# A change to a kernel

A Trainium2 kernel in raw Bass. Each change is traced through the code before it is run; then its result is given, and at the end why.

## The inputs

From the reference program:

~~~python
kernel_name = 'mk_xattn_ffn_d1_seqx_r8_4f8848'
~~~

The reference program's inputs, by name, type and shape:

~~~text
x: float32 [4, 256, 256]
ctx_1024: float32 [4, 256, 128]
L0_xattn_in_proj_w: float32 [256, 128]
L0_xattn_conv_w: float32 [256, 4]
L0_xattn_conv_b: float32 [256]
L0_xattn_x_proj_w: float32 [40, 256]
L0_xattn_dt_proj_w: float32 [256, 8]
L0_xattn_dt_proj_b: float32 [256]
L0_xattn_A_log: float32 [256, 16]
L0_xattn_D: float32 [256]
L0_ffn_sw1: float32 [2, 256, 176]
L0_ffn_sb1: float32 [2, 176]
L0_ffn_sw2: float32 [2, 176, 256]
L0_ffn_sb2: float32 [2, 256]
L0_ffn_rw1: float32 [32, 256, 176]
L0_ffn_rb1: float32 [32, 176]
L0_ffn_rw2: float32 [32, 176, 256]
L0_ffn_rb2: float32 [32, 256]
L0_ffn_router_w: float32 [256, 32]
L0_ffn_router_b: float32 [32]
~~~

## The kernel

This version passes the check below. Parts that the changes do not touch are left out, as marked.

~~~python
from contextlib import ExitStack
import concourse.bass as bass
from concourse import mybir
F32 = mybir.dt.float32
F32R = mybir.dt.float32r
BF16 = mybir.dt.bfloat16
ALU = mybir.AluOpType
ACT = mybir.ActivationFunctionType
AX = mybir.AxisListType
P = 128
B, L, DX = 4, 256, 256
DC_IN = 128
KD = DX // P
NS, DR, KC = 16, 8, 4
NR, NSH, HID, TOPK = 32, 2, 176, 6
NT_S = -(-NSH * HID // P)
NT_R = NR * HID // P
NT = NT_S + NT_R
PAIRS = [[0, 1], [2]] + [[t, t + 1] for t in range(NT_S, NT, 2)]
NP = len(PAIRS)
NPR = NT_R // 2
NC = NS // 2
GROW = 16
GEXP = P // GROW
NG = NR // GEXP
NPART = HID // GROW
NBC = 2 * NS
NXA = NBC + DR
EPS = 1e-5
LOWEST = -3.0e38
HUGE = 3.0e38
WCH = 4
NW = -(-NT // WCH)
WRING = 4
BRING = 4
PAR = {}
# ... lines 37 to 41 left out
NPAR = _at
NPAR_EARLY = PAR["cb"][1]
ZB = 4
SKEW = 3
RING = 6
B2_AT = 4
SINGLE0 = NP - NPR
BURING = 4
UNITS = [(("bu", _c, _k), max(2 * _c + _k - 1, 0)) for _c in range(NC) for _k in range(KD)]
for _c in range(NC):
# ... lines 52 to 55 left out
ZGATE = [("stats", 2), ("rs1", 3), ("nb1", 4), ("zz", 5), ("ez1", 6), ("ez2", 7), ("ez3", 8), ("zmul", 10)]
BACK = [("yfold", 16), ("x1", 17), ("mean", 18), ("centre", 19), ("sq", 19), ("var", 20), ("r2", 20), ("norm", 20), ("logits", 21),
        ("xh", 21), ("xl", 21), ("top", 21), ("ex", 22), ("gates", 22), ("turn", 23)]
THIS = UNITS + ZGATE + BACK
NEXT = [("xin", 14), ("cv0", 15), (("taps", 1, KC), 16), ("econv", 17), ("uclip", 17), ("usig", 18), ("u", 19), ("xall", 20),
        ("dtl", 21), ("dt", 21), ("sp", 22), ("over", 22), ("delta", 23)]
BEHIND = ("mean", "logits", "xall", "dt", "turn")
HEAD = [(("warm", None, 11), 0), ("xin", 0), ("cv0", 0), (("taps", 1, KC), 0), (("warm", "conv_done", 6), 0), ("econv", 0), ("uclip", 0),
        (("warm", "uclip_done", 6), 0), ("usig", 0), ("w1h", 0), ("w1l", 0), (("warm", "usig_done", 4), 0), ("u", 0), ("stats", 0), ("xall", 0),
        ("dtl", 0), ("w1h", 0), ("w1l", 0), ("dt", 0), ("sp", 0), ("over", 0), ("rs1", 0), ("w1h", 0), ("delta", 0), ("nb1", 0)]
HEAD += [(("bu", 0, _k), 0) for _k in range(KD)]
for _c in range(NC):
    HEAD += [(("decay", _c, _k), 0) for _k in range(KD)]
    HEAD += [(("bu", _c + 1, _k), 0) for _k in range(KD)] if _c + 1 < NC else []
    HEAD += [("w1l", 0)] if _c in (1, 3, 5, 6, 7) else []
    HEAD += [(n, 0) for n in ((), (), ("zz",), ("ez1",), ("ez2",), ("ez3",), (), ())[_c]]
    HEAD += [("w1h", 0)] if _c in (1, 2, 4, 5) else []
    HEAD += [("xin", 1), ("cv0", 1)] if _c == NC - 1 else []
    for _k in range(KD):
        HEAD += [(("scan", _c, _k), 0), (("prod", _c, _k), 0)]
    HEAD += [(("sum", _c - 1), 0)] if _c else []
HEAD += [("w1h", 0), ("w1l", 0), (("warm", None, 12), 0), (("sum", NC - 1), 0), ("w1h", 0), ("w1l", 0), ("w1h", 0), ("w1l", 0),
         (("warm", None, 14), 0), ("w1h", 0), ("zmul", 0), ("x1", 0), ("mean", 0), (("warm", None, 8), 0), (("taps", 1, 2), 1),
         ("centre", 0), ("sq", 0), ("w1l", 0), (("taps", 2, KC), 1), ("var", 0), ("w1h", 0), ("w1l", 0), ("r2", 0), ("econv", 1),
         (("warm", None, 24), 0), ("norm", 0), ("uclip", 1), ("xh", 0), ("logits", 0), ("usig", 1), ("xl", 0), ("top", 0),
         ("ex", 0), ("u", 1), ("gates", 0)]
OPEN = [[("xall", 1), ("dtl", 1)],
        [("dt", 1), ("sp", 1), ("over", 1), ("delta", 1)],
        [("spread", 0), ("turn", 0)] +
        [(n, 1) for n in (("bu", 0, 0), ("decay", 0, 0), ("bu", 0, 1), ("decay", 0, 1), ("bu", 1, 0), ("scan", 0, 0), ("prod", 0, 0),
                          ("decay", 1, 0), ("bu", 1, 1), ("scan", 0, 1), ("prod", 0, 1), ("decay", 1, 1), ("scan", 1, 0),
                          ("prod", 1, 0), ("fold", 1, 0), "stats")]]
SPLIT = []
BIG = 2.0 ** 63
def xattn_ffn_kernel(nc: bass.Bass, xT_d, xr_d, ctx_d, par_d, small_d, w1_d, w2_d, bc_d, gates_d, out_d):
    ctx = ExitStack()
    with ctx:
        def sb(name, shape, dt=F32):
            return ctx.enter_context(nc.sbuf_tensor(name, shape, dt))
        def ps(name, shape, dt=F32):
            return ctx.enter_context(nc.psum_tensor(name, shape, dt))
        def sem(name):
            return ctx.enter_context(nc.semaphore(name))
# ... lines 99 to 102 left out
        w1h = sb("w1h", [P, NT, KD * P], F32R)
        w1l = sb("w1l", [P, NT, KD * P], F32R)
        w2 = sb("w2", [P, RING, 2, DX])
        with nc.sbuf_tensor("bt", [P, BRING, 2, L], F32) as bt, nc.sbuf_tensor("ct", [P, BRING, 2, L], F32) as ct:
# ... lines 107 to 109 left out
        gt = sb("gt", [P, NG, L])
        stage = sb("stage", [P, WRING, WCH * KD * P])
        def pv(name):
            return par[:, PAR[name][0]:PAR[name][1]]
        win, cb, dtb, dd, rb, b1, ident = (pv(n) for n in ("win", "cb", "dtb", "dd", "rb", "b1", "ident"))
        xall = pv("xall").rearrange("p (k m) -> p k m", k=KD)
# ... lines 116 to 118 left out
        b2x = small[:]
# ... lines 120 to 128 left out
        cv = sb("cv", [P, KD, L])
# ... lines 130 to 132 left out
        delta = sb("delta", [P, KD, L])
        du = sb("du", [P, KD, L])
        sz = sb("sz", [P, KD, L])
# ... lines 136 to 138 left out
        x1 = sb("x1", [P, 2, KD, L])
        dtl = xd[NBC:NXA, :]
        sp, ez = e1, cv
        y = pr[:, :, 0:L]
        xs, sq = ya[:, :, L:2 * L], y
        wide = ya[:, :, 0:L]
        r2, n1, n2 = pr[:, 0, L:2 * L], pr[:, 1, L:2 * L], pr[:, 0, 0:L]
        xh = sb("xh", [P, 2, KD, L], F32R)
        xl = sb("xl", [P, 2, KD, L], F32R)
# ... lines 148 to 152 left out
        ex = sb("ex", [P, 2, NR])
# ... lines 154 to 158 left out
        gT = sb("gT", [NR + NSH, L])
# ... lines 160 to 163 left out
        acc = ps("acc", [P, KD, L])
        dA = [ps(f"dA{k}", [P, 2, L]) for k in range(KD)]
        xdt, xc = dA
        misc = ps("misc", [P, 2, L])
# ... lines 168 to 172 left out
        ld_c = [sem(f"ld_c_{i}") for i in range(BRING)]
        ld_w2 = [sem(f"ld_w2_{i}") for i in range(RING)]
        ld_g = [sem(f"ld_g_{i}") for i in range(2)]
        w1h_done, w1l_done = sem("w1h_done"), sem("w1l_done")
        dve_front_step, dve_z_step, dve_back_step, dve_router_step = (sem(n) for n in ("dve_front_step", "dve_z_step",
                                                                                        "dve_back_step",
                                                                                        "dve_router_step"))
        act_front_step, act_z_step = sem("act_front_step"), sem("act_z_step")
        aexp_done, aneg_done, const_done = sem("aexp_done"), sem("aneg_done"), sem("const_done")
        names = ["xin_done", "conv_done", "econv_done", "u_done", "xall_done", "dtl_done", "bc_spilled", "dt_done", "abs_done", "wide_done", "spread_done",
                 "v_done", "sp_done", "delta_done", "zz_done", "ez_done", "zmul_done", "bu_done", "da_ready",
                 "scan_done", "prod_done", "y_folded", "x1_done", "xs_done", "mean_done", "sq_done", "xc_done", "var_done", "r2_done",
                 "xh_done", "xl_done", "logits_done", "nm_done", "ex_done", "g34_done", "turned", "gates_done",
                 "z_ready", "relu_done", "hg_done", "ot_done", "stored", "spilled", "lnvar_done", "aggr_done", "rs1_done", "nb1_done",
                 "cv0_done", "y_added", "uclip_done", "usig_done", "hh_done", "hl_done", "w2h_done", "w2l_done",
                 "l2_done", "ones_done"]
        S = {n: sem(n) for n in names}
        block = ctx.enter_context(nc.Block())
        def wait_w2(eng, b, p):
            eng.wait_ge(ld_w2[p % RING], b * (16 * NP // RING) + 16 * (p // RING + 1))
        def wait_bc(eng, ld, b, c):
            eng.wait_ge(ld[c % BRING], b * (16 * NC // BRING) + 16 * (c // BRING + 1))
        def flat(t):
            return t[:, :, :].rearrange("p a b -> p (a b)")
        class Steps:
            def __init__(self, eng, s, per):
                self.eng, self.s, self.n, self.per, self.base = eng, s, per, per, 0
            def start(self, b):
                assert self.n == self.per, self.n
                self.n, self.base = 0, b * self.per
            def did(self, ins):
                ins.then_inc(self.s, 1)
                self.n += 1
            def wait(self):
                self.eng.wait_ge(self.s, self.base + self.n)
            def then(self, ins):
                self.did(ins)
                self.wait()
        def run(eng, pair, step):
            def beside(b, p, this=True, later=True):
                return ([(n, b + 1) for n, at in THIS if this and at == p] +
                        [(n, b + 2) for n, at in NEXT if later and at == p])
            for name, b in HEAD:
                step(name, b)
            for p in range(SKEW):
                pair(0, p, OPEN[p])
            with eng.Fori(0, B - 2) as i:
                for p in range(SKEW, NP):
                    pair(i, p, beside(i, p))
                for p in range(SKEW):
                    pair(i + 1, p, beside(i + 1, p))
            for p in range(SKEW, NP):
                pair(B - 2, p, beside(B - 2, p, later=False))
            for p in range(SKEW):
                pair(B - 1, p, [])
            for p in range(SKEW, NP):
                pair(B - 1, p, [])
        def before(b, p, d):
            return (b, p - d) if p >= d else (b - 1, p - d + NP)
        def exists(b, p, d):
            return not (type(b) is int and b == 0 and p < d)
        def split(b, p):
            return p in SPLIT or (type(b) is int and b == B - 1)
        def nth_split(b, p):
            return b * len(SPLIT) + sum(split(b, q) for q in range(p + 1))
        def first(b):
            return type(b) is int and b == 0
        def xin(b):
            return z[ZB - 1] if type(b) is int and b == 1 else misc
        def newton(b):
            return (z[1][:, 0, :], z[2][:, 0, :]) if first(b) else (n1, n2)
        def products(b, c):
            return (pr, ya)[c % 2] if first(b) else (pr if c else ya)
        @block.sync
        def _(eng):
# ... lines 248 to 252 left out
            for b in range(2):
                eng.dma_start(x1[:, b], xT_d[:, :, b, :]).then_inc(ld_xT, 16)
            def load_w1(i):
                a, e = i * WCH, min(NT, (i + 1) * WCH)
                if i >= WRING:
                    eng.wait_ge(w1l_done, i - WRING + 1)
                eng.dma_start(stage[:, i % WRING, 0:(e - a) * KD * P].rearrange("p (t m) -> p t m", m=KD * P),
                              w1_d[:, a:e, :]).then_inc(ld_w1[i % WRING], 16)
            def spill_bc(b):
                eng.wait_ge(S["dtl_done"], b + 1)
                eng.dma_start(bc_d[b % 2], xd[0:NBC, :]).then_inc(S["bc_spilled"], 16)
            def load_bc(b, c):
                if b * NC + c >= BRING:
                    eng.wait_ge(S["prod_done"], (b * NC + c - BRING + 1) * KD)
                else:
                    eng.wait_ge(S["bc_spilled"], 16)
                if c == 0:
                    eng.wait_ge(S["bc_spilled"], 16 * b + 16)
                for row, dst, ld in ((2 * c, bt, ld_b), (NS + 2 * c, ct, ld_c)):
                    eng.dma_start(dst[:, c % BRING], bc_d[b % 2, row:row + 2, :].rearrange(
                        "(o n) l -> o n l", o=1).broadcast_to([P, 2, L])).then_inc(ld[c % BRING], 16)
            def load_w2(p):
                t, n = PAIRS[p][0], len(PAIRS[p])
                eng.dma_start(w2[:, p % RING, 0:n, :], w2_d[:, t:t + n, :]).then_inc(ld_w2[p % RING], 16)
            def load_xr(b):
                eng.dma_start(xr[:, b % 2], xr_d[:, b]).then_inc(ld_xr, 16)
            def store(b):
                eng.wait_ge(S["ot_done"], b + 2)
                eng.dma_start(out_d[:, :, b, :], x1[:, b % 2]).then_inc(S["stored"], 16)
            def next_w2(b, p):
                eng.wait_ge(S["l2_done"], b * NP + p + 1)
                load_w2((p + RING) % NP)
            def load_gates(b, half):
                for g in (2 * half, 2 * half + 1):
                    eng.dma_start(gt[:, g, :], gates_d[b % 2, g * GEXP:(g + 1) * GEXP, :].rearrange(
                        "(e o) l -> e o l", o=1).broadcast_to([GEXP, GROW, L])).then_inc(ld_g[half], 16)
# ... lines 289 to 313 left out
            for b in range(B):
                eng.wait_ge(S["gates_done"], b + 1)
                eng.dma_start(gates_d[b % 2], gT[0:NR, :]).then_inc(S["spilled"], 16)
                eng.wait_ge(S["spilled"], 16 * b + 16)
                if b:
                    eng.wait_ge(S["hg_done"], (b - 1) * NP + SINGLE0 + NPART)
                    load_gates(b, 0)
                    eng.wait_ge(S["hg_done"], b * NP)
                load_gates(b, 1)
                for p in range(NP):
# ... lines 324 to 335 left out
                    if p == SKEW + 4 and 0 < b < B - 1:
                        eng.wait_ge(S["stored"], 16 * b + 16)
                        eng.dma_start(x1[:, (b + 1) % 2], xT_d[:, :, b + 1, :]).then_inc(ld_xT, 16)
                    if p == 8 and b + 2 < B:
                        eng.wait_ge(S["zz_done"], b + 1)
                        load_xr(b + 2)
                    if p == 6 and b == 0:
                        eng.wait_ge(S["xin_done"], 2)
                        for f in range(2, B):
                            eng.dma_start(ctxT[:, f % 2], ctx_d[:, f]).then_inc(ld_ctx, 16)
                    if p >= SKEW:
                        if b < B - 1 or p - SKEW < NP - RING:
                            next_w2(b, p - SKEW)
                    elif b:
                        next_w2(b - 1, p - SKEW + NP)
            store(B - 1)
            eng.wait_ge(S["stored"], 16 * (B + 1))
        @block.tensor
        def _(pe):
            def sum_states(c):
                for k in range(KD):
                    for j in range(2):
                        if j == 0:
                            pe.wait_ge(S["prod_done"], c * KD + k + 1)
                        mm = pe.matmul(acc[:, k, :], ident, (pr, ya)[c % 2][:, k, j * L:(j + 1) * L],
                                       start=c + k + j == 0, stop=c == NC - 1 and j == 1, skip_group_check=True)
                mm.then_inc(S["y_added"], 1)
            def step(name, b):
                if name[0] == "sum":
# ... lines 365 to 371 left out
                elif name == "xin":
                    if first(b):
                        pe.wait_ge(ld_early, 32)
                    else:
                        pe.wait_ge(ld_ctx, 16 * b)
                        if not (type(b) is int and b == 1):
                            pe.wait_ge(S["gates_done"], b - 1)
                            pe.wait_ge(S["zmul_done"], b)
                    for k in range(KD):
                        mm = pe.matmul(xin(b)[:, k, :], win[:, k * P:(k + 1) * P], ctxT[:, b % 2, :], start=True, stop=True)
                    mm.then_inc(S["xin_done"], 1)
                elif name == "xall":
                    if first(b):
                        pe.wait_ge(ld_par, 32)
                    else:
                        pe.wait_ge(S["prod_done"], b * NC * KD)
                    pe.wait_ge(S["u_done"], b + 1)
                    for k in range(KD):
                        mm = pe.matmul(xdt[0:NXA, 0, :], xall[:, k, :], u[:, k, :], start=k == 0, stop=k == KD - 1)
                    mm.then_inc(S["xall_done"], 1)
                elif name == "dt":
                    pe.wait_ge(S["dtl_done"], b + 1)
                    for k in range(KD):
                        mm = pe.matmul(xdt[:, k, :], dtw[:, k * P:(k + 1) * P], dtl, start=True, stop=True)
                    mm.then_inc(S["dt_done"], 1)
                elif name == "mean":
                    if first(b):
                        pe.wait_ge(const_done, 3)
                    pe.wait_ge(S["x1_done"], b + 1)
                    for k in range(KD):
                        mm = pe.matmul(misc[:, 0, :], meanw[:], x1[:, b % 2, k, :], start=k == 0, stop=k == KD - 1)
                    mm.then_inc(S["mean_done"], 1)
                elif name == "var":
                    pe.wait_ge(S["sq_done"], b + 1)
                    for k in range(KD):
                        mm = pe.matmul(misc[:, 0, :], meanw[:], sq[:, k, :], start=k == 0, stop=k == KD - 1)
                    mm.then_inc(S["var_done"], 1)
                elif name == "spread":
                    pe.wait_ge(S["wide_done"], 1)
                    for g in range(2):
                        for t in range(2):
                            mm = pe.matmul(misc[:, g, t * P:(t + 1) * P], wide[:, t, g * P:(g + 1) * P], ident,
                                           start=True, stop=True)
                    mm.then_inc(S["spread_done"], 1)
                elif name == "turn":
                    pe.wait_ge(S["g34_done"], b + 1)
                    if first(b):
                        pe.wait_ge(ld_g[0], 32)
                    for t in range(2):
                        mm = pe.matmul(misc[0:NR + NSH, 1, t * P:(t + 1) * P], g34[:, t, :], ident, start=True, stop=True)
                    mm.then_inc(S["turned"], 1)
                elif name == "logits":
                    pe.wait_ge(S["xs_done"], b + 1)
                    for t in range(2):
                        for k in range(KD):
                            mm = pe.matmul(misc[:, t, 0:NR], xs[:, k, t * P:(t + 1) * P], rw[:, k, :],
                                           start=k == 0, stop=k == KD - 1)
                    mm.then_inc(S["logits_done"], 1)
            def second_layer(b, p):
                if split(b, p):
                    pe.wait_ge(S["hl_done"], nth_split(b, p))
                    pe.wait_ge(S["w2l_done"], nth_split(b, p))
                else:
                    pe.wait_ge(S["hg_done"], b * NP + p + 1)
                    wait_w2(pe, b, p)
                if p == 0:
                    pe.wait_ge(S["ot_done"], b + 1)
                for i, t in enumerate(PAIRS[p]):
                    for k in range(KD):
                        one = slice(k * P, (k + 1) * P)
                        parts = [(w2[:, p % RING, i, one], hg[:, p % 4, i, :])]
                        if split(b, p):
                            lo, hi = w2l[:, p % 4, i, one], w2h[:, p % 4, i, one]
                            parts = [(lo, hh[:, p % SKEW, i, :]), (hi, hl[:, p % SKEW, i, :]),
                                     (hi, hh[:, p % SKEW, i, :])]
                        for n, (weights, h) in enumerate(parts):
                            last = p == NP - 1 and i + 1 == len(PAIRS[p]) and n + 1 == len(parts)
                            mm = pe.matmul(acc[:, k, :], weights, h, start=t + k + n == 0, stop=last,
                                           skip_group_check=True)
                mm.then_inc(S["l2_done"], 1)
                if p == B2_AT:
                    for k in range(KD):
                        pe.matmul(acc[:, k, :], b2x[:, k * P:(k + 1) * P], gT[:], start=False, stop=False,
                                  skip_group_check=True)
            def pair(b, p, beside):
                if p == 0:
                    pe.wait_ge(S["xl_done"], b + 1)
                if exists(b, p, ZB):
                    pe.wait_ge(S["hg_done"], b * NP + p - ZB + 1)
                for i, t in enumerate(PAIRS[p]):
                    if t % WCH == 0:
                        pe.wait_ge(w1l_done, t // WCH + 1)
                    for k in range(KD):
                        one = slice(k * P, (k + 1) * P)
                        xh_, xl_ = xh[:, b % 2, k, :], xl[:, b % 2, k, :]
                        pe.matmul(z[p % ZB][:, i, :], w1l[:, t, one], xh_, start=k == 0, stop=False)
                        pe.matmul(z[p % ZB][:, i, :], w1h[:, t, one], xl_, start=False, stop=False)
                        mm = pe.matmul(z[p % ZB][:, i, :], w1h[:, t, one], xh_, start=False, stop=k == KD - 1)
                mm.then_inc(S["z_ready"], 1)
                for name, at in beside:
                    if name not in BEHIND:
                        step(name, at)
                if exists(b, p, SKEW):
                    second_layer(*before(b, p, SKEW))
                for name, at in beside:
                    if name in BEHIND:
                        step(name, at)
# ... lines 479 to 482 left out
        def _(act):
# ... lines 484 to 486 left out
            def split_w1(n):
                for i in todo[:n]:
                    a, e = i * WCH, min(NT, (i + 1) * WCH)
                    act.wait_ge(ld_w1[i % WRING], 16 * (i // WRING + 1))
                    act.activation(w1h[:, a:e, :].rearrange("p t m -> p (t m)"), stage[:, i % WRING, 0:(e - a) * KD * P],
                                   ACT.Copy).then_inc(w1h_done, 1)
                del todo[:n]
            def step(name, b):
                if name == "cv0":
                    fr.start(b)
                    if first(b):
                        act.wait_ge(ld_early, 32)
                    else:
                        act.wait_ge(S["ez_done"], b)
                    act.wait_ge(S["xin_done"], b + 1)
                    for k in range(KD):
                        ins = act.activation(cv[:, k, :], xin(b)[:, k, :], ACT.Identity, scale=cw[:, k, KC - 1:KC],
                                             bias=cb[:, k:k + 1])
                    ins.then_inc(S["cv0_done"], 1)
                elif name == "econv":
                    act.wait_ge(S["conv_done"], b + 1)
                    act.activation(e1[:], cv[:], ACT.Exp, scale=-1.0).then_inc(S["econv_done"], 1)
                elif name == "usig":
                    if first(b):
                        act.wait_ge(ld_par, 32)
                        act.activation(aneg[:], pv("alog"), ACT.Exp).then_inc(aexp_done, 1)
                    act.wait_ge(S["uclip_done"], b + 1)
                    fr.then(act.activation(e1[:], e1[:], ACT.Ln))
                    act.activation(e1[:], e1[:], ACT.Exp, scale=-1.0).then_inc(S["usig_done"], 1)
                elif name == "dtl":
                    act.wait_ge(S["xall_done"], b + 1)
                    if not first(b):
                        act.wait_ge(S["bc_spilled"], 16 * b)
                        act.wait_ge(S["dt_done"], b)
                    act.activation(xd[:], xdt[0:NXA, 0, :], ACT.Copy).then_inc(S["dtl_done"], 1)
                elif name == "sp":
                    act.wait_ge(S["dt_done"], b + 1)
                    for k in range(KD):
                        ins = act.activation(sp[:, k, :], xdt[:, k, :], ACT.Abs, bias=dtb[:, k:k + 1])
                    ins.then_inc(S["abs_done"], 1)
                    act.wait_ge(S["abs_done"], b + 1)
                    fr.then(act.activation(sp[:], sp[:], ACT.Exp, scale=-1.0))
                    act.activation(sp[:], sp[:], ACT.Ln, bias=1.0).then_inc(S["sp_done"], 1)
                elif name[0] == "decay":
                    c, k = name[1:]
                    if c:
                        act.wait_ge(S["prod_done"], (b * NC + c - 1) * KD + k + 1)
                    else:
                        act.wait_ge(S["delta_done"], b + 1)
# ... lines 536 to 546 left out
                elif name == "rs1":
                    zs.start(b)
                    act.wait_ge(S["aggr_done"], b + 1)
                    zs.then(act.activation(rs1[:], mv[:, :, 1], ACT.Ln, bias=epsc[:]))
                    act.activation(rs1[:], rs1[:], ACT.Exp, scale=-0.5).then_inc(S["rs1_done"], 1)
                elif name == "zz":
                    act.wait_ge(S["nb1_done"], b + 1)
# ... lines 554 to 557 left out
                elif name == "ez1":
                    act.wait_ge(S["zz_done"], b + 1)
                    act.wait_ge(S["u_done"], b + 1)
                    zs.did(act.activation(ez[:], sz[:], ACT.Exp, scale=-1.0))
                elif name == "ez2":
                    zs.wait()
                    zs.did(act.activation(ez[:], ez[:], ACT.Ln, bias=1.0))
                elif name == "ez3":
                    zs.wait()
                    act.activation(misc[:], ez[:], ACT.Exp, scale=-1.0).then_inc(S["ez_done"], 1)
                elif name == "sq":
                    act.wait_ge(S["xc_done"], b + 1)
                    act.activation(sq, xc[:], ACT.Square).then_inc(S["sq_done"], 1)
                elif name == "r2":
                    act.wait_ge(S["var_done"], b + 1)
                    act.activation(r2, misc[:, 0, :], ACT.Ln, bias=epsc[:]).then_inc(S["lnvar_done"], 1)
                    act.wait_ge(S["lnvar_done"], b + 1)
                    act.activation(r2, r2, ACT.Exp, scale=-0.5).then_inc(S["r2_done"], 1)
                elif name == "xh":
                    act.wait_ge(S["xs_done"], b + 1)
                    act.activation(xh[:, b % 2], xs, ACT.Copy).then_inc(S["xh_done"], 1)
                elif name == "spread":
                    act.wait_ge(S["spread_done"], 1)
                    act.activation(gt[:, 0:2, :], misc[:], ACT.Copy).then_inc(ld_g[0], 32)
                elif name == "turn":
                    act.wait_ge(S["turned"], b + 1)
                    act.activation(gT[:], misc[0:NR + NSH, 1, :], ACT.Copy).then_inc(S["gates_done"], 1)
                elif name == "ex":
                    act.wait_ge(S["nm_done"], b + 1)
                    for t in range(2):
                        ins = act.activation(ex[:, t, :], lg[:, t, 0:NR], ACT.Exp, bias=nm[:, t:t + 1])
                    ins.then_inc(S["ex_done"], 1)
            def pair(b, p, beside):
                act.wait_ge(S["z_ready"], b * NP + p + 1)
                for i, t in enumerate(PAIRS[p]):
                    ins = act.activation(z[p % ZB][:, i, :], z[p % ZB][:, i, :], ACT.Relu, bias=b1[:, t:t + 1])
                ins.then_inc(S["relu_done"], 1)
                if exists(b, p, 1) and split(*before(b, p, 1)):
                    upper_h(*before(b, p, 1))
                if split(b, p):
                    n = len(PAIRS[p])
                    wait_w2(act, b, p)
                    act.activation(w2h[:, p % 4, 0:n, :], w2[:, p % RING, 0:n, :], ACT.Copy).then_inc(S["w2h_done"], 1)
                for name, at in beside:
                    step(name, at)
            def upper_h(b, p):
                n = len(PAIRS[p])
                act.wait_ge(S["hg_done"], b * NP + p + 1)
                act.activation(hh[:, p % SKEW, 0:n], hg[:, p % 4, 0:n], ACT.Copy).then_inc(S["hh_done"], 1)
            run(act, pair, step)
            act.wait_ge(S["l2_done"], B * NP - SKEW)
            upper_h(B - 1, NP - 1)
        @block.vector
        def _(dve):
# ... lines 612 to 616 left out
            dve.memset(zeros, 0.0).then_inc(const_done, 1)
            dve.memset(lg[:], LOWEST).then_inc(S["ot_done"], 1)
            dve.memset(g34[:], 1.0 / NSH).then_inc(S["stored"], 16)
            def step(name, b):
                if name[0] == "taps":
                    if name[1] == 1:
                        fr.start(b)
                        if first(b):
                            dve.wait_ge(ld_early, 32)
                        dve.wait_ge(S["xin_done"], b + 1)
                        dve.wait_ge(S["cv0_done"], b + 1)
                    for s in range(*name[1:]):
# ... lines 629 to 641 left out
                elif name == "u":
                    if first(b):
                        dve.wait_ge(ld_par, 32)
                        dve.wait_ge(aexp_done, 1)
                        dve.tensor_scalar(aneg[:], aneg[:], -1.0, None, ALU.mult).then_inc(aneg_done, 1)
                    dve.wait_ge(S["usig_done"], b + 1)
                    dve.tensor_tensor(u[:], cv[:], e1[:], ALU.mult).then_inc(S["u_done"], 1)
                elif name == "over":
                    dve.wait_ge(S["abs_done"], b + 1)
                    for k in range(KD):
                        fr.did(dve.tensor_scalar(xdt[:, k, :], xdt[:, k, :], dtb[:, k:k + 1], 0.0, ALU.add, ALU.max))
                elif name == "delta":
                    dve.wait_ge(S["sp_done"], b + 1)
                    fr.wait()
                    fr.then(dve.tensor_tensor(delta[:], xdt[:], sp[:], ALU.add))
                    dve.tensor_tensor(du[:], delta[:], u[:], ALU.mult).then_inc(S["delta_done"], 1)
                elif name[0] == "scan":
                    c, k = name[1:]
# ... lines 660 to 662 left out
                    dve.tensor_tensor_scan(flat(dA[k]), flat(dA[k]), bu[:, (c * KD + k) % BURING, :], 0.0, ALU.mult,
                                           ALU.add).then_inc(S["scan_done"], 1)
                elif name[0] == "prod":
                    c, k = name[1:]
                    wait_bc(dve, ld_c, b, c)
                    if c > 1:
                        if first(b):
                            dve.wait_ge(S["y_added"], c - 1)
                        else:
                            dve.wait_ge(S["y_folded"], ((b - 1) * NC + c - 2) * KD + k + 1)
                    if type(b) is int and (b, c) == (1, 0):
                        dve.wait_ge(S["spread_done"], 1)
                    dve.wait_ge(S["scan_done"], (b * NC + c) * KD + k + 1)
                    dve.tensor_tensor(products(b, c)[:, k, :], flat(dA[k]), flat(ct[:, c % BRING]),
                                      ALU.mult).then_inc(S["prod_done"], 1)
                elif name == "stats":
                    zs.start(b)
# ... lines 680 to 682 left out
                    zs.wait()
                    dve.memset(sink[:], 0.0)
                    for k in range(KD):
                        ins = dve.bn_aggr(mv[:, k, :], st6[:, k, :])
                    ins.then_inc(S["aggr_done"], 1)
                elif name == "nb1":
                    dve.wait_ge(S["rs1_done"], b + 1)
                    dve.scalar_tensor_tensor(nb1[:], mv[:, :, 0], -1.0, rs1[:], ALU.mult,
                                             ALU.mult).then_inc(S["nb1_done"], 1)
                elif name == "zmul":
                    dve.wait_ge(S["ez_done"], b + 1)
                    dve.tensor_tensor(sz[:], sz[:], misc[:], ALU.mult).then_inc(S["zmul_done"], 1)
                elif name == "x1":
                    bk.start(b)
                    if first(b):
                        dve.wait_ge(S["y_added"], NC)
                    else:
                        dve.wait_ge(S["y_folded"], b * NC * KD)
                    dve.wait_ge(ld_xT, b * 16 + 16)
                    ysum = acc if first(b) else y
# ... lines 703 to 705 left out
                    bk.wait()
                    dve.wait_ge(S["zmul_done"], b + 1)
                    bk.then(dve.tensor_tensor(xc[:], xc[:], sz[:], ALU.mult))
                    dve.tensor_tensor(x1[:, b % 2], xc[:], x1[:, b % 2], ALU.add).then_inc(S["x1_done"], 1)
                elif name == "centre":
                    dve.wait_ge(S["mean_done"], b + 1)
                    dve.tensor_tensor(xc[:], x1[:, b % 2], misc[:, 0:1, :].broadcast_to([P, KD, L]),
                                      ALU.subtract).then_inc(S["xc_done"], 1)
                elif name == "norm":
# ... lines 715 to 720 left out
                    dve.tensor_tensor(xs, xc[:], n2.rearrange("p (o l) -> p o l", o=1).broadcast_to([P, KD, L]),
                                      ALU.mult).then_inc(S["xs_done"], 1)
                elif name == "xl":
                    dve.wait_ge(S["xh_done"], b + 1)
                    dve.tensor_tensor(xl[:, b % 2], xs, xh[:, b % 2].bitcast(F32), ALU.subtract).then_inc(S["xl_done"], 1)
                elif name == "top":
                    own.start(b)
# ... lines 728 to 733 left out
                    own.wait()
                    dve.tensor_scalar(nm[:], m8[:, :, 0], -1.0, None, ALU.mult).then_inc(S["nm_done"], 1)
                elif name == "gates":
                    own.then(dve.memset(m8[:, :, TOPK:8], LOWEST))
# ... lines 738 to 746 left out
                    if first(b):
                        for t in range(2):
                            ins = dve.tensor_scalar(wide[:, t, :].rearrange("p (e o) -> p e o", o=GROW),
                                                    em[:, t, 0:2 * GEXP].rearrange("p (e o) -> p e o", o=1).broadcast_to(
                                                        [P, 2 * GEXP, GROW]), rsm[:, t:t + 1], None, ALU.mult)
                        ins.then_inc(S["wide_done"], 1)
                    for t in range(2):
                        ins = dve.tensor_scalar(g34[:, t, 0:NR], em[:, t, :], rsm[:, t:t + 1], None, ALU.mult)
                    ins.then_inc(S["g34_done"], 1)
            def pair(b, p, beside):
                dve.wait_ge(S["relu_done"], b * NP + p + 1)
                n = len(PAIRS[p])
                if p >= SINGLE0:
                    half = (p - SINGLE0) // NPART
                    dve.wait_ge(ld_g[half], (b + 1) * 32)
                    ins = dve.tensor_tensor(hg[:, p % 4], z[p % ZB][:], gt[:, 2 * half:2 * half + 2, :], ALU.mult)
                else:
                    ins = dve.tensor_scalar(hg[:, p % 4, 0:n], z[p % ZB][:, 0:n, :], 1.0 / NSH, None, ALU.mult)
                ins.then_inc(S["hg_done"], 1)
                if exists(b, p, 1) and split(*before(b, p, 1)):
                    lower_h(*before(b, p, 1))
                if p == SKEW - 1 and exists(b, p, SKEW):
                    final(*before(b, p, SKEW)[:1])
                for name, at in beside:
                    step(name, at)
            def lower_h(b, p):
                n = len(PAIRS[p])
                dve.wait_ge(S["hh_done"], nth_split(b, p))
                dve.tensor_tensor(hl[:, p % SKEW, 0:n], hg[:, p % 4, 0:n], hh[:, p % SKEW, 0:n].bitcast(F32),
                                  ALU.subtract).then_inc(S["hl_done"], 1)
            def final(b):
                dve.wait_ge(S["l2_done"], b * NP + NP)
                dve.tensor_tensor(x1[:, b % 2], acc[:], x1[:, b % 2], ALU.add).then_inc(S["ot_done"], 1)
            run(dve, pair, step)
            dve.wait_ge(S["l2_done"], B * NP - SKEW)
            lower_h(B - 1, NP - 1)
            final(B - 1)
        @block.gpsimd
        def _(pool):
            todo = list(range(NW))
            def split_w1(n):
                for i in todo[:n]:
                    a, e = i * WCH, min(NT, (i + 1) * WCH)
                    pool.wait_ge(w1h_done, i + 1)
                    pool.tensor_tensor(w1l[:, a:e, :].rearrange("p t m -> p (t m)"),
                                       stage[:, i % WRING, 0:(e - a) * KD * P],
                                       w1h[:, a:e, :].rearrange("p t m -> p (t m)").bitcast(F32),
                                       ALU.subtract).then_inc(w1l_done, 1)
                del todo[:n]
            def step(name, b):
                if name == "w1l":
                    split_w1(1)
                elif name[0] == "bu":
                    c, k = name[1:]
                    r = (c * KD + k) % BURING
                    if c == 0:
                        pool.wait_ge(S["delta_done"], b + 1)
                    if c * KD + k >= BURING or not first(b):
                        pool.wait_ge(S["scan_done"], (b * NC + c) * KD + k + 1 - BURING)
                    wait_bc(pool, ld_b, b, c)
                    pool.tensor_tensor(bu[:, r, :].rearrange("p (j l) -> p j l", j=2), bt[:, c % BRING],
                                       du[:, k:k + 1, :].broadcast_to([P, 2, L]), ALU.mult).then_inc(S["bu_done"], 1)
                elif name[0] == "fold":
                    c, k = name[1:]
                    if c:
                        pool.wait_ge(S["prod_done"], (b * NC + c) * KD + k + 1)
                        if c > 1:
                            pool.wait_ge(S["y_folded"], ((b - 1) * NC + c - 2) * KD + k + 1)
                        pool.tensor_tensor(ya[:, k, :], ya[:, k, :], pr[:, k, :], ALU.add).then_inc(S["y_folded"], 1)
                elif name == "yfold":
                    for k in range(KD):
                        pool.wait_ge(S["y_folded"], ((b - 1) * NC + NC - 2) * KD + k + 1)
                        pool.tensor_tensor(y[:, k, :], ya[:, k, 0:L], ya[:, k, L:2 * L],
                                           ALU.add).then_inc(S["y_folded"], 1)
            def pair(b, p, beside):
                for name, at in beside:
                    step(name, at)
                if split(b, p):
                    n = len(PAIRS[p])
                    pool.wait_ge(S["w2h_done"], nth_split(b, p))
                    pool.tensor_tensor(w2l[:, p % 4, 0:n, :], w2[:, p % RING, 0:n, :],
                                       w2h[:, p % 4, 0:n, :].bitcast(F32), ALU.subtract).then_inc(S["w2l_done"], 1)
            run(pool, pair, step)
def kernel(**inputs):
# ... lines 831 to 833 left out
    def get(n):
        return np.asarray(inputs[n])
    def halves(a):
        return a.reshape((KD, P) + a.shape[1:]).swapaxes(0, 1)
# ... lines 838 to 846 left out
    order = np.arange(NR * HID).reshape(NG // 2, 2, GEXP, NPART, GROW).transpose(0, 3, 1, 2, 4).ravel()
# ... lines 848 to 858 left out
    def put(name, a):
        par[:, PAR[name][0]:PAR[name][1]] = a.reshape(P, -1)
# ... lines 861 to 886 left out
    args = [nc.dram_tensor(k, a.shape, mybir.dt.from_np(a.dtype), kind="ExternalInput").ap() for k, a in arrays.items()]
    out = nc.dram_tensor("out_0", (P, KD, B, L), F32, kind="ExternalOutput").ap()
    bc = nc.dram_tensor("bc", (2, 2 * NS, L), F32).ap()
    gates = nc.dram_tensor("gates", (2, NR, L), F32).ap()
# ... lines 891 to 895 left out
~~~

## The check

Each version is built for the chip and then run in the instruction-level simulator with its race detector on. The run must end, and the outputs must be finite and agree with the reference within bounds. A version can fail by a data race, a semaphore race, a deadlock, NaN or inf, wrong values, a read of memory that it has not written, or a refusal by the build. The simulator fills memory that was never written with NaN and refuses most reads of bytes that still belong to an earlier tile. The race detector takes semaphore waits and drains, with what follows from them, as order. Queue order serves between TensorE's matmuls and transposes, except in the row-tile case below; on another engine it does not order a compute instruction's write after an earlier compute instruction's read, whatever the distance. It also counts as data races, when nothing orders them, two engines on one PSUM bank and 32-partition quadrant, reads included; two matmuls from different row tiles of one tiling mode into one bank and quadrant; and two Pool instructions in which different Q7 cores both read or both write the same 16 partitions, the cores being counted from each operand's start partition. A wait on an engine's compute instruction covers its earlier compute instructions. Most reads of SBUF or PSUM bytes last written under another tensor's name are refused, padding included.

## Change 1, to the kernel above

~~~diff
--- before.py
+++ after.py
@@ -68,20 +68,20 @@
     HEAD += [(("decay", _c, _k), 0) for _k in range(KD)]
     HEAD += [(("bu", _c + 1, _k), 0) for _k in range(KD)] if _c + 1 < NC else []
     HEAD += [("w1l", 0)] if _c in (1, 3, 5, 6, 7) else []
-    HEAD += [(n, 0) for n in ((), (), ("zz",), ("ez1",), ("ez2",), ("ez3",), (), ())[_c]]
+    HEAD += [(n, 0) for n in ((), (), ("zz",), ("ez1",), ("ez2",), ("ez3",), ("zmul",), ())[_c]]
     HEAD += [("w1h", 0)] if _c in (1, 2, 4, 5) else []
     HEAD += [("xin", 1), ("cv0", 1)] if _c == NC - 1 else []
     for _k in range(KD):
         HEAD += [(("scan", _c, _k), 0), (("prod", _c, _k), 0)]
     HEAD += [(("sum", _c - 1), 0)] if _c else []
 HEAD += [("w1h", 0), ("w1l", 0), (("warm", None, 12), 0), (("sum", NC - 1), 0), ("w1h", 0), ("w1l", 0), ("w1h", 0), ("w1l", 0),
-         (("warm", None, 14), 0), ("w1h", 0), ("zmul", 0), ("x1", 0), ("mean", 0), (("warm", None, 8), 0), (("taps", 1, 2), 1),
-         ("centre", 0), ("sq", 0), ("w1l", 0), (("taps", 2, KC), 1), ("var", 0), ("w1h", 0), ("w1l", 0), ("r2", 0), ("econv", 1),
-         (("warm", None, 24), 0), ("norm", 0), ("uclip", 1), ("xh", 0), ("logits", 0), ("usig", 1), ("xl", 0), ("top", 0),
-         ("ex", 0), ("u", 1), ("gates", 0)]
-OPEN = [[("xall", 1), ("dtl", 1)],
-        [("dt", 1), ("sp", 1), ("over", 1), ("delta", 1)],
-        [("spread", 0), ("turn", 0)] +
+         (("taps", 1, 2), 1), (("warm", None, 14), 0), ("w1h", 0), ("x1", 0), ("mean", 0), (("warm", None, 8), 0), (("taps", 2, 3), 1),
+         ("centre", 0), ("sq", 0), ("w1l", 0), (("taps", 3, KC), 1), ("var", 0), ("econv", 1), ("uclip", 1), ("r2", 0),
+         (("warm", None, 24), 0), ("norm", 0), ("usig", 1), ("xh", 0), ("logits", 0), ("w1h", 0), ("w1l", 0), ("u", 1), ("xl", 0),
+         ("top", 0), ("ex", 0), ("xall", 1), ("gates", 0), ("dtl", 1)]
+OPEN = [[("dt", 1), ("sp", 1), ("over", 1), ("delta", 1)],
+        [("spread", 0), ("turn", 0)],
+        [("acc_free", 0)] +
         [(n, 1) for n in (("bu", 0, 0), ("decay", 0, 0), ("bu", 0, 1), ("decay", 0, 1), ("bu", 1, 0), ("scan", 0, 0), ("prod", 0, 0),
                           ("decay", 1, 0), ("bu", 1, 1), ("scan", 0, 1), ("prod", 0, 1), ("decay", 1, 1), ("scan", 1, 0),
                           ("prod", 1, 0), ("fold", 1, 0), "stats")]]
@@ -179,7 +179,7 @@
                                                                                         "dve_router_step"))
         act_front_step, act_z_step = sem("act_front_step"), sem("act_z_step")
         aexp_done, aneg_done, const_done = sem("aexp_done"), sem("aneg_done"), sem("const_done")
-        names = ["xin_done", "conv_done", "econv_done", "u_done", "xall_done", "dtl_done", "bc_spilled", "dt_done", "abs_done", "wide_done", "spread_done",
+        names = ["xin_done", "conv_done", "econv_done", "u_done", "xall_done", "dtl_done", "bc_spilled", "dt_done", "abs_done", "wide_done", "half_done", "half_added", "spread_done",
                  "v_done", "sp_done", "delta_done", "zz_done", "ez_done", "zmul_done", "bu_done", "da_ready",
                  "scan_done", "prod_done", "y_folded", "x1_done", "xs_done", "mean_done", "sq_done", "xc_done", "var_done", "r2_done",
                  "xh_done", "xl_done", "logits_done", "nm_done", "ex_done", "g34_done", "turned", "gates_done",
@@ -235,6 +235,10 @@
             return p in SPLIT or (type(b) is int and b == B - 1)
         def nth_split(b, p):
             return b * len(SPLIT) + sum(split(b, q) for q in range(p + 1))
+        def final_batch(b):
+            return type(b) is int and b == B - 1
+        def total(b, k):
+            return dA[0][:, 0, :] if k and final_batch(b) else acc[:, k, :]
         def first(b):
             return type(b) is int and b == 0
         def xin(b):
@@ -348,8 +352,11 @@
                             next_w2(b, p - SKEW)
                     elif b:
                         next_w2(b - 1, p - SKEW + NP)
-            store(B - 1)
-            eng.wait_ge(S["stored"], 16 * (B + 1))
+            eng.wait_ge(S["half_added"], 1)
+            eng.dma_start(out_d[:, 0, B - 1, :], x1[:, (B - 1) % 2, 0, :]).then_inc(S["stored"], 16)
+            eng.wait_ge(S["ot_done"], B + 1)
+            eng.dma_start(out_d[:, 1, B - 1, :], x1[:, (B - 1) % 2, 1, :]).then_inc(S["stored"], 16)
+            eng.wait_ge(S["stored"], 16 * (B + 2))
         @block.tensor
         def _(pe):
             def sum_states(c):
@@ -410,13 +417,13 @@
                     pe.wait_ge(S["wide_done"], 1)
                     for g in range(2):
                         for t in range(2):
-                            mm = pe.matmul(misc[:, g, t * P:(t + 1) * P], wide[:, t, g * P:(g + 1) * P], ident,
+                            mm = pe.matmul(acc[:, g, t * P:(t + 1) * P], wide[:, t, g * P:(g + 1) * P], ident,
                                            start=True, stop=True)
                     mm.then_inc(S["spread_done"], 1)
+                elif name == "acc_free":
+                    pe.wait_ge(ld_g[0], 32)
                 elif name == "turn":
                     pe.wait_ge(S["g34_done"], b + 1)
-                    if first(b):
-                        pe.wait_ge(ld_g[0], 32)
                     for t in range(2):
                         mm = pe.matmul(misc[0:NR + NSH, 1, t * P:(t + 1) * P], g34[:, t, :], ident, start=True, stop=True)
                     mm.then_inc(S["turned"], 1)
@@ -436,8 +443,11 @@
                     wait_w2(pe, b, p)
                 if p == 0:
                     pe.wait_ge(S["ot_done"], b + 1)
-                for i, t in enumerate(PAIRS[p]):
-                    for k in range(KD):
+                order = [(i, k) for i in range(len(PAIRS[p])) for k in range(KD)]
+                if final_batch(b) and p == NP - 1:
+                    order = [(i, k) for k in range(KD) for i in range(len(PAIRS[p]))]
+                for i, k in order:
+                        t = PAIRS[p][i]
                         one = slice(k * P, (k + 1) * P)
                         parts = [(w2[:, p % RING, i, one], hg[:, p % 4, i, :])]
                         if split(b, p):
@@ -446,12 +456,14 @@
                                      (hi, hh[:, p % SKEW, i, :])]
                         for n, (weights, h) in enumerate(parts):
                             last = p == NP - 1 and i + 1 == len(PAIRS[p]) and n + 1 == len(parts)
-                            mm = pe.matmul(acc[:, k, :], weights, h, start=t + k + n == 0, stop=last,
+                            mm = pe.matmul(total(b, k), weights, h, start=t + n == 0 and (k == 0 or final_batch(b)), stop=last,
                                            skip_group_check=True)
+                            if last and final_batch(b) and k == 0:
+                                mm.then_inc(S["half_done"], 1)
                 mm.then_inc(S["l2_done"], 1)
                 if p == B2_AT:
                     for k in range(KD):
-                        pe.matmul(acc[:, k, :], b2x[:, k * P:(k + 1) * P], gT[:], start=False, stop=False,
+                        pe.matmul(total(b, k), b2x[:, k * P:(k + 1) * P], gT[:], start=False, stop=False,
                                   skip_group_check=True)
             def pair(b, p, beside):
                 if p == 0:
@@ -497,7 +509,7 @@
                     if first(b):
                         act.wait_ge(ld_early, 32)
                     else:
-                        act.wait_ge(S["ez_done"], b)
+                        act.wait_ge(S["zmul_done" if type(b) is int and b == 1 else "ez_done"], b)
                     act.wait_ge(S["xin_done"], b + 1)
                     for k in range(KD):
                         ins = act.activation(cv[:, k, :], xin(b)[:, k, :], ACT.Identity, scale=cw[:, k, KC - 1:KC],
@@ -564,7 +576,7 @@
                     zs.did(act.activation(ez[:], ez[:], ACT.Ln, bias=1.0))
                 elif name == "ez3":
                     zs.wait()
-                    act.activation(misc[:], ez[:], ACT.Exp, scale=-1.0).then_inc(S["ez_done"], 1)
+                    act.activation(ez[:] if first(b) else misc[:], ez[:], ACT.Exp, scale=-1.0).then_inc(S["ez_done"], 1)
                 elif name == "sq":
                     act.wait_ge(S["xc_done"], b + 1)
                     act.activation(sq, xc[:], ACT.Square).then_inc(S["sq_done"], 1)
@@ -578,7 +590,7 @@
                     act.activation(xh[:, b % 2], xs, ACT.Copy).then_inc(S["xh_done"], 1)
                 elif name == "spread":
                     act.wait_ge(S["spread_done"], 1)
-                    act.activation(gt[:, 0:2, :], misc[:], ACT.Copy).then_inc(ld_g[0], 32)
+                    act.activation(gt[:, 0:2, :], acc[:], ACT.Copy).then_inc(ld_g[0], 32)
                 elif name == "turn":
                     act.wait_ge(S["turned"], b + 1)
                     act.activation(gT[:], misc[0:NR + NSH, 1, :], ACT.Copy).then_inc(S["gates_done"], 1)
@@ -689,7 +701,7 @@
                     dve.wait_ge(S["rs1_done"], b + 1)
                     dve.scalar_tensor_tensor(nb1[:], mv[:, :, 0], -1.0, rs1[:], ALU.mult,
                                              ALU.mult).then_inc(S["nb1_done"], 1)
-                elif name == "zmul":
+                elif name == "zmul" and not first(b):
                     dve.wait_ge(S["ez_done"], b + 1)
                     dve.tensor_tensor(sz[:], sz[:], misc[:], ALU.mult).then_inc(S["zmul_done"], 1)
                 elif name == "x1":
@@ -780,7 +792,11 @@
             run(dve, pair, step)
             dve.wait_ge(S["l2_done"], B * NP - SKEW)
             lower_h(B - 1, NP - 1)
-            final(B - 1)
+            e = (B - 1) % 2
+            dve.wait_ge(S["half_done"], 1)
+            dve.tensor_tensor(x1[:, e, 0, :], total(B - 1, 0), x1[:, e, 0, :], ALU.add).then_inc(S["half_added"], 1)
+            dve.wait_ge(S["l2_done"], B * NP)
+            dve.tensor_tensor(x1[:, e, 1, :], total(B - 1, 1), x1[:, e, 1, :], ALU.add).then_inc(S["ot_done"], 1)
         @block.gpsimd
         def _(pool):
             todo = list(range(NW))
@@ -796,6 +812,9 @@
             def step(name, b):
                 if name == "w1l":
                     split_w1(1)
+                elif name == "zmul" and first(b):
+                    pool.wait_ge(S["ez_done"], 1)
+                    pool.tensor_tensor(sz[:], sz[:], ez[:], ALU.mult).then_inc(S["zmul_done"], 1)
                 elif name[0] == "bu":
                     c, k = name[1:]
                     r = (c * KD + k) % BURING
~~~

### Trace

1. The diff, in order.
 - HEAD: ("zmul", 0) moves to _c = 6. The batch-1 taps are split (1,2), (2,3), (3,KC). econv/uclip/usig/u of batch 1 and one w1h/w1l pair move, and xall/dtl of batch 1 come in from OPEN.
 - OPEN: dt..delta(1) at p=0, spread/turn at p=1, new "acc_free" at p=2.
 - Two semaphores are added: half_done, half_added.
 - total(b,k): in batch 3 the k=1 sum goes to dA[0][:,0,:].
 - sync tail: two half stores, final wait 16*(B+2).
 - PE: spread writes acc, not misc. turn loses its ld_g[0] wait, which acc_free takes. second_layer gets a new order, start flags and half_done.
 - ACT: cv0(1) waits zmul_done. ez3(0) writes ez (cv), not misc. spread reads acc.
 - DVE: zmul(0) is dropped and final(3) is split. Pool: zmul(0) is added.

2. Constants: NT_S=3, NT_R=44, NT=47, NW=12, NP=24, SINGLE0=2, NPART=11, B=4. Each PSUM tensor [P,2,256] F32 is 2 KiB, one bank: acc, dA0, dA1, misc, four z.

3. Does Pool zmul(0) read ready and legal bytes? It waits `S["ez_done"], 1`, incremented by ez3(0), which now writes ez=cv in SBUF. Both operands, sz and cv, are in SBUF, so GpSimd's lack of PSUM access does not matter. sz came from ACT's zz(0), earlier than ez3 on ACT, so the wait covers it. All operands start at partition 0, so each core keeps its own partitions.

4. Can cv be overwritten under that read? The next writer is cv0(1), at _c=7 after zmul at _c=6. Its wait is now `zmul_done` ≥ 1 for b=1, and the taps wait cv0_done ≥ 2. For b ≥ 2 cv0 waits ez_done ≥ b, and ez3 there only reads cv. The in-place ez3(0) follows `zs.wait()` on ez2.

5. Does zmul_done, now raised by two engines, confuse a wait? Pool gives the first increment. DVE gives later ones in zmul(1), after DVE's x1(0), which waits zmul_done ≥ 1. So Pool's is ordered before DVE's second, and xin(2)'s wait for 2 is unambiguous. zz(1)'s rewrite of sz on ACT follows ACT's own cv0(1) wait, and DVE's x1(0) read of sz precedes nb1(1).

6. Could Pool stall in the head? Before zmul it does bu(7,k), needing scans of chunk 5, and w1l number 6. w1h counts up to there: 3 before the loop, then 4, 5, 6, 7 at _c=1,2,4,5, so w1h_done 6 is reachable. New tail: w1h 1+2+1+1 gives 12, and w1l also reaches 12 = NW. Each w1l follows its w1h in the list.

7. The new tail as a dependency chain:
 - DVE: taps1, x1, taps2, centre, taps3, uclip, norm, u, xl, top, gates.
 - ACT: sq, econv, r2, usig, xh, w1h, ex, dtl.
 - PE: mean, var, logits, xall.
 econv needs taps3; uclip needs econv; r2 needs var, itself after sq and centre; usig needs uclip; norm needs r2; u needs usig; xall needs u. Each producer stands earlier in the common list, so there is no cycle. The tap bodies and the warm step are partly left out (kernel, lines 629 to 641 and 365 to 371). The former text already split taps by s, and fr.start still runs once, at (1,2).

8. Is u(1) a write against x1(0)'s possible read of u on the same engine? u waits usig_done 2, usig waits uclip_done 2, and uclip is after x1 on DVE. That wait covers x1. econv(1) on e1 waits conv_done, after DVE's delta(0) read. sp(1) on e1 follows dt, dtl, xall and u.

9. xall(1) writes bank dA0: it waits prod_done ≥ 16, all batch-0 products, and u_done ≥ 2. The back half of batch 0 uses dA1 as xc. dtl(1) waits xall_done 2, bc_spilled 16 and dt_done 1; dt(1) waits dtl_done 2. The bank is shared in sequence only.

10. Spread into acc. PE waits wide_done 1, from DVE gates(0), later than x1(0)'s read of acc. ACT reads acc after spread_done and raises ld_g[0] by 32. The next PE write to acc is second_layer(0,0), issued at p=3; PE passes acc_free at p=2 first. ACT's spread is in pair 1, which needs z_ready 2, issued before acc_free, so no hang. The stale has_written bits are cleared by the start=True of t=0,k=0, which clears the whole bank as the Trainium skill's PSUM page states; k=1 then overwrites.

11. Is turn(0) safe without the ld_g[0] wait? misc no longer holds spread data. The last of its earlier readers on each engine are DVE top, covered by g34_done, and ACT's r2, which DVE waited for in norm. ez3(1) later writes misc on ACT after a zs.wait that covers turn's read; xin(2) waits gates_done 1 and zmul_done 2.

12. The last batch: is dA0 free? Batch 3 pairs have [] beside, and no batch-4 front exists (later=False). The last dA0 readers are the DVE batch-3 products; PE's second_layer(3,0) waits `ot_done` ≥ 4, which DVE raises in final(2) afterwards. For p<3 the lagging layer is (2, p+21), so total still gives acc. The symbolic b in Fori is never final.

13. Flags: at t=0,n=0 both k have start in batch 3, one in acc, one in dA0, each first in its bank. b2x at p=4 uses total too, with start False. For non-final batches `t + n == 0 and k == 0` equals the old test.

14. At p=23 the order is (0,0),(1,0),(0,1),(1,1). half_done goes on the i=1,n=2,k=0 matmul; l2_done on the last k=1 one, so one matmul never carries both. DVE then reads acc while PE still writes dA0: different banks. Its second add waits l2_done 96, then reads dA0. This closes the question of a bank conflict.

15. Stores: half_added gates x1[:,1,0,:], ot_done 5 gates x1[:,1,1,:]; the bytes are disjoint from DVE's second write. stored reaches 16 + 3*16 + 2*16 = 96 = 16*6, needing every increment, so two transfers in flight cannot satisfy it early.

16. Early dt..delta at p=0: ACT sp waits dt_done, after pair 0's relu; DVE over and delta wait abs_done and sp_done. du's earlier Pool readers were waited for by the scans, and no step depends on later pairs. "acc_free" matches no printed branch on ACT, DVE or Pool.

17. Weighing: no fault was found. The riskiest new access is the reuse of acc for spread, closed by `pe.wait_ge(ld_g[0], 32)` in acc_free before the first second_layer; next is DVE reading acc beside PE writes, closed by total's separate bank. Left-out tap and warm lines leave a small doubt. The forecast is a pass.

Verdict before the run: it passes the check (chance of passing: 88 in 100).

### Result

The version passed the check.

## Why change 1 passed

A near version failed with a data race:

~~~text
RaceCondition: Single-core race (core 0)
WRITE(cv) without proper synchronization with prior op READ(cv) which is Pool instruction #29, but this WRITE is only synchronized with Pool instructions through #21.
Prior Instruction I-4389 :  PL TensorTensor wait:S[ez_done]>=1 out=[dt.float32@sz_set:[[512, 128], [1, 512]]] in=[dt.float32@sz_set:[[512, 128], [1, 512]], dt.float32@cv_set:[[512, 128], [1, 512]]] op=AluOpType.mult  update:S[zmul_done]++1
[cut]
~~~

From that version to this one:

~~~diff
--- before.py
+++ after.py
@@ -69,8 +69,7 @@
     HEAD += [(("bu", _c + 1, _k), 0) for _k in range(KD)] if _c + 1 < NC else []
     HEAD += [("w1l", 0)] if _c in (1, 3, 5, 6, 7) else []
-    HEAD += [(n, 0) for n in ((), (), ("zz",), ("ez1",), ("ez2",), ("ez3",), (), ())[_c]]
+    HEAD += [(n, 0) for n in ((), (), ("zz",), ("ez1",), ("ez2",), ("ez3",), ("zmul",), ())[_c]]
     HEAD += [("w1h", 0)] if _c in (1, 2, 4, 5) else []
-    HEAD += [("xin", 1), ("cv0", 1)] if _c == NC - 2 else []
-    HEAD += [("zmul", 0)] if _c == NC - 1 else []
+    HEAD += [("xin", 1), ("cv0", 1)] if _c == NC - 1 else []
     for _k in range(KD):
         HEAD += [(("scan", _c, _k), 0), (("prod", _c, _k), 0)]
@@ -83,4 +82,5 @@
 OPEN = [[("dt", 1), ("sp", 1), ("over", 1), ("delta", 1)],
         [("spread", 0), ("turn", 0)],
+        [("acc_free", 0)] +
         [(n, 1) for n in (("bu", 0, 0), ("decay", 0, 0), ("bu", 0, 1), ("decay", 0, 1), ("bu", 1, 0), ("scan", 0, 0), ("prod", 0, 0),
                           ("decay", 1, 0), ("bu", 1, 1), ("scan", 0, 1), ("prod", 0, 1), ("decay", 1, 1), ("scan", 1, 0),
@@ -421,4 +421,6 @@
                                            start=True, stop=True)
                     mm.then_inc(S["spread_done"], 1)
+                elif name == "acc_free":
+                    pe.wait_ge(ld_g[0], 32)
                 elif name == "turn":
                     pe.wait_ge(S["g34_done"], b + 1)
@@ -442,6 +444,4 @@
                 if p == 0:
                     pe.wait_ge(S["ot_done"], b + 1)
-                    if first(b):
-                        pe.wait_ge(ld_g[0], 32)
                 order = [(i, k) for i in range(len(PAIRS[p])) for k in range(KD)]
                 if final_batch(b) and p == NP - 1:
@@ -510,5 +510,5 @@
                         act.wait_ge(ld_early, 32)
                     else:
-                        act.wait_ge(S["ez_done"], b)
+                        act.wait_ge(S["zmul_done" if type(b) is int and b == 1 else "ez_done"], b)
                     act.wait_ge(S["xin_done"], b + 1)
                     for k in range(KD):
~~~

The easiest place to break was `cv`. `ez` is `cv` by `sp, ez = e1, cv`, and zmul(0) now has Pool read `ez[:]`, so the exponential result must stay in `cv` until Pool has read it. The next writer is ACT's cv0(1).

The near version kept `act.wait_ge(S["ez_done"], b)` there. That semaphore is raised by ACT's own ez3, before Pool reads, so it says nothing about Pool. The message names the Pool TensorTensor reading `cv_set` and raising `zmul_done`. It says the write to `cv` was synchronized only through Pool #21, while the read is #29. The writer is cut from the message; likely it is cv0(1), the first printed write after ez3.

Here cv0(1) waits `zmul_done` ≥ 1, which Pool's multiply itself raises, and the taps that rewrite `cv` wait `cv0_done` ≥ 2 behind it. zmul(0) also stands at `_c` 6, ahead of cv0(1) at 7. List order alone would not help, since the two run on different engines.

In the starting kernel ez3(0) wrote `misc` and DVE read that, so no Pool read of `cv` existed and `ez_done` was enough. The deciding rule is the race detector's, as the message shows: a write needs a wait that covers the earlier read on the other engine.

On a chip. No chip run of this version is shown, and a pass in the simulator leaves that open.

The trace in hindsight. The forecast was right. Step 4 decided it: it asked whether `cv` could be overwritten under Pool's read and closed that with cv0's wait on `zmul_done` ≥ 1, the very line whose `ez_done` form the near version carried. Step 17 ranked the reuse of `acc` as riskiest instead, though step 4 had already covered the more fragile place.

Recounted: 12 for both w1 splits, `prod_done` 16, `l2_done` 96, `stored` 96. Steps 7 and 11 rested partly on left-out lines (taps, warm and norm bodies); the pass settles that doubt for the simulator.

To carry over. When a product moves to another engine and reads a buffer in place of the old one, find that buffer's next writer and check that its wait is on the reader's completion, not on the semaphore that only says the data was produced.
